# A change to a kernel

A Trainium2 kernel in raw Bass. Each change is traced through the code before it is run; then its result is given, and at the end why.

## The inputs

From the reference program:

~~~python
kernel_name = 'mk_dlrm_tower_d1_rec_r8_a82cc0'
~~~

The reference program's inputs, by name, type and shape:

~~~text
r_dense_features: float32 [2048, 128]
ids: int32 [2048, 26]
tbl_0: float32 [1000, 128]
tbl_1: float32 [1000, 128]
tbl_2: float32 [12500, 128]
tbl_3: float32 [1250, 128]
tbl_4: float32 [125000, 128]
tbl_5: float32 [1250, 128]
tbl_6: float32 [1250, 128]
tbl_7: float32 [1000, 128]
tbl_8: float32 [12500, 128]
tbl_9: float32 [1000, 128]
tbl_10: float32 [12500, 128]
tbl_11: float32 [1000, 128]
tbl_12: float32 [12500, 128]
tbl_13: float32 [1000, 128]
tbl_14: float32 [1000, 128]
tbl_15: float32 [12500, 128]
tbl_16: float32 [1000, 128]
tbl_17: float32 [12500, 128]
tbl_18: float32 [1000, 128]
tbl_19: float32 [1000, 128]
tbl_20: float32 [12500, 128]
tbl_21: float32 [1250, 128]
tbl_22: float32 [12500, 128]
tbl_23: float32 [1000, 128]
tbl_24: float32 [1000, 128]
tbl_25: float32 [1000, 128]
W_top1: float32 [607, 512]
b_top1: float32 [512]
W_top2: float32 [512, 256]
b_top2: float32 [256]
W_top3: float32 [256, 1]
~~~

## The kernel

This version passes the check below.

~~~python
from contextlib import ExitStack
import concourse.bass as bass
from concourse import mybir
F32 = mybir.dt.float32
F32R = mybir.dt.float32r
I32 = mybir.dt.int32
U32 = mybir.dt.uint32
ALU = mybir.AluOpType
ACT = mybir.ActivationFunctionType
P = 128
BATCH = 2048
D = 128
NF = 26
GROUP = 256
NGROUP = BATCH // GROUP
TILES = GROUP // P
NJ, NP = 4, 64
NQ = NP // TILES
SLOTS = 32
VOCAB = [1000, 1000, 12500, 1250, 125000, 1250, 1250, 1000, 12500, 1000, 12500, 1000, 12500,
         1000, 1000, 12500, 1000, 12500, 1000, 1000, 12500, 1250, 12500, 1000, 1000, 1000]
NX = 6
SMALL = 1000
VC = 8
VP = SMALL // VC
PICKED = [f for f in range(NF) if VOCAB[f] == SMALL][:NX]
GATHERED = [f for f in range(NF) if f not in PICKED]
NG = len(GATHERED)
ORDER = GATHERED + PICKED
NPAIR = NF * (NF + 1) // 2
PCH = [(c, min(P, NPAIR - c)) for c in range(0, NPAIR, P)]
OFF = [s * NF - s * (s - 1) // 2 for s in range(NF)]
H1, H2 = 512, 256
M1, M2 = H1 // P, H2 // P
RING = 3
STAGE = 3
HALF = (NX + 1) // 2
TRUNS = [(s, min(4, NG + 1 - s)) for s in range(0, NG + 1, 4)]
TUNITS = [(t, s, n) for t in range(TILES) for s, n in TRUNS]
GUNITS = NP // 4
GTUNITS = [list(range(f, min(f + 4, NF))) for f in range(0, NF, 4)]
PICK_UNITS = [list(range(k, min(k + 2, NX))) for k in range(0, NX, 2)]
FILL = {"G": [0], "GT": [1, 2], "ZT": [3], "L1": [4], "L2": [5], "L3": []}
LATE = 5
MIDDLE = 2
E0, E1, G0, G1, T0, T1, H0, H1B = range(8)
BANK = {("T", u): (E0, E1, T0, T1)[u % 4] for u in range(len(TUNITS))}
BANK |= {("G", u): (G0, G1, H0, H1B)[u % 4] for u in range(GUNITS)}
BANK |= {("GT", u): (T0, T1, G0, G1)[u % 4] for u in range(len(GTUNITS))}
BANK |= {("ZT", 0): G1, ("ZT", 1): T0, ("L1", 0): H0, ("L1", 1): H1B, ("L2", 0): H0, ("L2", 1): H1B, ("L3", 0): H0}
BANK |= {("PICK", u): (E0, E1)[u % 2] for u in range(len(PICK_UNITS))}
USES = list(BANK)
AHEAD = (GUNITS // TILES - 2, GUNITS // TILES - 2)
BEFORE = {use: sum(BANK[o] == BANK[use] for o in USES[:n]) for n, use in enumerate(USES)}
PER_GROUP = [sum(BANK[o] == b for o in USES) for b in range(8)]
EARLY = [sum(BANK[o] == b for o in USES if o[0] == "PICK") for b in range(8)]
FULL_PER_GROUP = [n - early for n, early in zip(PER_GROUP, EARLY)]
def build(nc, dense, idx, rows, gathered_tables, picked_tables, w1p, w1a, w1b, b1, w2, b2, w3,
          ident_in, vid_in, y):
    with ExitStack() as ctx:
        def sb(name, shape, dt=F32):
            return ctx.enter_context(nc.sbuf_tensor(name, shape, dt))
        def sem(name):
            return ctx.enter_context(nc.semaphore(name))
        idx_sb = [sb(f"idx{h}", [P, TILES, NG], U32) for h in (0, 1)]
        dense_sb = [sb(f"dense{h}", [P, TILES, D]) for h in (0, 1)]
        rows_sb = [sb(f"rows{q}", [P, HALF, GROUP], I32) for q in (0, 1)]
        E = sb("E", [P, 2 * TILES, NG, D])
        ET = sb("ET", [P, NP, NJ, SLOTS])
        shared = sb("shared", [P, max(STAGE * VC * D, NP * NF + BATCH)])
        raw = shared[:, 0:STAGE * VC * D].rearrange("p (n m) -> p n m", n=STAGE)
        G = shared[:, 0:NP * NF].rearrange("q (p f) -> q p f", p=NP)
        Z = shared[0:NP, NP * NF:NP * NF + NJ * NPAIR].rearrange("p (j m) -> p j m", j=NJ)
        y_row = shared[NP:NP + 1, NP * NF:NP * NF + BATCH]
        table_hi = sb("table_hi", [P, NX, VC * D], F32R)
        table_lo = sb("table_lo", [P, NX, VC * D], F32R)
        onehot = sb("onehot", [P, RING, VC, GROUP], F32R)
        zT_hi = sb("zT_hi", [P, len(PCH), GROUP], F32R)
        zT_lo = sb("zT_lo", [P, len(PCH), GROUP], F32R)
        xT_hi = sb("xT_hi", [P, GROUP], F32R)
        xT_lo = sb("xT_lo", [P, GROUP], F32R)
        h1T = sb("h1T", [P, M1, GROUP])
        h2T = sb("h2T", [P, M2, GROUP])
        ident = sb("ident", [P, P])
        vid = sb("vid", [P, VC])
        w1p_hi = sb("w1p_hi", [P, len(PCH), H1], F32R)
        w1p_lo = sb("w1p_lo", [P, len(PCH), H1], F32R)
        w1d_hi = sb("w1d_hi", [P, H1], F32R)
        w1d_lo = sb("w1d_lo", [P, H1], F32R)
        w1_raw = E[:, 2 * TILES - 1, :, :].rearrange("p a b -> p (a b)")
        w1p_raw = w1_raw[:, 0:len(PCH) * H1].rearrange("p (c m) -> p c m", c=len(PCH))
        w1a_raw = w1_raw[:, 3 * H1:4 * H1]
        w1b_raw = w1_raw[:, 4 * H1:5 * H1]
        w2_sb = sb("w2_sb", [P, M1, H2])
        w3_sb = sb("w3_sb", [P, M2])
        b1_sb = sb("b1_sb", [P, M1])
        b2_sb = sb("b2_sb", [P, M2])
        bank = [ctx.enter_context(nc.psum_tensor(f"bank_{n}", [P, 512], F32))
                for n in ("E0", "E1", "G0", "G1", "T0", "T1", "H0", "H1")]
        consts_loaded = sem("consts_loaded")
        weights_loaded = sem("weights_loaded")
        w1_loaded = sem("w1_loaded")
        idx_loaded = [sem(f"idx_loaded{h}") for h in (0, 1)]
        dense_loaded = [sem(f"dense_loaded{h}") for h in (0, 1)]
        rows_loaded = [sem(f"rows_loaded{q}") for q in (0, 1)]
        raw_loaded = [sem(f"raw_loaded{n}") for n in range(STAGE)]
        gathered = [[sem(f"gathered{n}_{k}") for k in range(len(TRUNS))] for n in range(2 * TILES)]
        hi_ready = sem("hi_ready")
        lo_ready = sem("lo_ready")
        w1d_sum = sem("w1d_sum")
        w1_hi_ready = sem("w1_hi_ready")
        w1_ready = sem("w1_ready")
        z_hi_ready = sem("z_hi_ready")
        x_lo_ready = sem("x_lo_ready")
        onehot_ready = sem("onehot_ready")
        onehot_used = sem("onehot_used")
        bank_full = [sem(f"bank_full{b}") for b in range(8)]
        bank_empty = [sem(f"bank_empty{b}") for b in range(8)]
        pe_turns = sem("pe_turns")
        pool_turns = sem("pool_turns")
        y_ready = sem("y_ready")
        y_stored = sem("y_stored")
        block = ctx.enter_context(nc.Block())
        def wait_empty(eng, use, i, h):
            b = BANK[use]
            eng.wait_ge(bank_empty[b], i * (2 * PER_GROUP[b]) + (h * PER_GROUP[b] + EARLY[b] + BEFORE[use] + 1))
        def wait_copied(eng, uses, i, h):
            for use in {BANK[u]: u for u in uses}.values():
                b = BANK[use]
                eng.wait_ge(bank_empty[b], i * (2 * PER_GROUP[b]) + (h * PER_GROUP[b] + EARLY[b] + BEFORE[use] + 2))
        def wait_full(eng, use, i, h):
            b = BANK[use]
            n = FULL_PER_GROUP[b]
            eng.wait_ge(bank_full[b], i * (2 * n) + (h * n + BEFORE[use] + 1))
        def picked(i, h, k):
            return i * (2 * NX) + (h * NX + k + 1)
        def group_no(i, h):
            return i * 2 + h
        def et_slots(tile, s, n):
            return ET[:, NQ * tile:NQ * (tile + 1), :, s:s + n].rearrange("d q j f -> d f j q")
        @block.sync
        def _(sync):
            def load_gather_inputs(i, h):
                g = group_no(i, h)
                sync.dma_start(idx_sb[h][:, :, :],
                               idx[bass.ds(g * TILES, TILES), :, :].rearrange("t p f -> p t f")
                               ).then_inc(idx_loaded[h], 16)
                sync.dma_start(dense_sb[h][:, :, :],
                               dense[bass.ds(g * TILES, TILES), :, :].rearrange("t p d -> p t d")
                               ).then_inc(dense_loaded[h], 16)
            def load_rows(i, h, first=False):
                for q in (0, 1):
                    tables = range(q * HALF, min((q + 1) * HALF, NX))
                    if not first:
                        sync.wait_ge(onehot_ready, picked(i, h - 1, tables[-1]))
                    src = rows[:, tables[0]:tables[-1] + 1, bass.ds(group_no(i, h) * GROUP, GROUP)]
                    sync.dma_start(rows_sb[q][:, 0:len(tables), :], src.to_broadcast([P, len(tables), GROUP])
                                   ).then_inc(rows_loaded[q], 16)
            def load_raw(n):
                if n >= STAGE:
                    sync.wait_ge(lo_ready, n - STAGE + 1)
                src = picked_tables[n].rearrange("(p c) d -> p (c d)", c=VC)
                for a, b in ((0, 112), (112, VP)):
                    sync.dma_start(raw[a:b, n % STAGE, :], src[a:b, :]).then_inc(raw_loaded[n % STAGE], 16)
            load_gather_inputs(0, 0)
            load_raw(0)
            load_rows(0, 0, first=True)
            load_raw(1)
            load_raw(2)
            load_gather_inputs(0, 1)
            for n in range(3, NX):
                load_raw(n)
            load_rows(0, 1)
            with sync.Fori(1, NGROUP // 2) as i:
                for h in (0, 1):
                    wait_full(sync, ("T", len(TUNITS) - 1), i - 1, h)
                    load_gather_inputs(i, h)
                    load_rows(i, h)
            sync.wait_ge(y_ready, 1)
            sync.dma_start(y.rearrange("(a s) -> a s", a=1), y_row).then_inc(y_stored, 16)
            sync.wait_ge(y_stored, 16)
        @block.gpsimd
        def _(pool):
            with pool.Fori(0, NGROUP // 2) as i:
                for h in (0, 1):
                    pool.wait_ge(idx_loaded[h], i * 16 + 16)
                    pool.sem_inc(pool_turns, 1)
                    for t in range(TILES):
                        if (h, t) == (1, TILES - 1):
                            pool.wait_ge(w1_ready, 1)
                        for run, (s, n) in enumerate(TRUNS):
                            for table in range(max(s, 1) - 1, s + n - 1):
                                pool.indirect_dma_start(
                                    out=E[:, h * TILES + t, table, :], out_offset=None,
                                    in_=gathered_tables[table],
                                    in_offset=bass.IndirectOffsetOnAxis(ap=idx_sb[h][:, t, table:table + 1], axis=0),
                                ).then_inc(gathered[h * TILES + t][run], 16)
        @block.tensor
        def _(pe):
            def pick(k, i, h, first=False):
                use = ("PICK", k // 2)
                pe.wait_ge(onehot_ready, picked(i, h, k))
                if k % 2 == 0 and not first:
                    wait_empty(pe, use, i, h - 1)
                for c in range(VC):
                    for part in (table_hi, table_lo):
                        last = nc.tensor.matmul(
                            bank[BANK[use]][:, (k % 2) * GROUP:(k % 2 + 1) * GROUP],
                            part[0:VP, k, c * D:(c + 1) * D], onehot[0:VP, k % RING, c, :],
                            start=(c == 0 and part is table_hi), stop=(c == VC - 1 and part is table_lo))
                last.then_inc(onehot_used, 1)
            def fill(stage, i, h, more):
                if more:
                    for k in FILL[stage]:
                        pick(k, i, h + 1)
            def transpose_rows(t, i, h):
                pe.wait_ge(dense_loaded[h], i * 16 + 16)
                for u, (tile, s, n) in enumerate(TUNITS):
                    if tile != t:
                        continue
                    tables = n - (s == 0)
                    pe.wait_ge(gathered[h * TILES + t][s // 4], i * (16 * tables) + 16 * tables)
                    wait_empty(pe, ("T", u), i, h)
                    b = BANK["T", u]
                    for k in range(n):
                        src = dense_sb[h][:, t, :] if s + k == 0 else E[:, h * TILES + t, s + k - 1, :]
                        last = nc.tensor.transpose(bank[b][:, k * P:(k + 1) * P], src, ident[:, :])
                    last.then_inc(bank_full[b], 1)
            def gram(units, i, h):
                for u in units:
                    t, first = divmod(u, GUNITS // TILES)
                    if first == 0:
                        wait_copied(pe, [("T", n) for n, unit in enumerate(TUNITS) if unit[0] == t], i, h)
                    b = BANK["G", u]
                    wait_empty(pe, ("G", u), i, h)
                    for k in range(4):
                        p = 4 * u + k
                        last = nc.tensor.matmul(
                            bank[b][:, k * NJ * NF:(k + 1) * NJ * NF].rearrange("m (j f) -> m j f", j=NJ),
                            ET[:, p, :, :].rearrange("d j s -> d (j s)"), ET[:, p, :, 0:NF],
                            start=True, stop=True)
                    last.then_inc(bank_full[b], 1)
            def group(i, h, more=True):
                transpose_rows(0, i, h)
                gram(range(AHEAD[h]), i, h)
                transpose_rows(1, i, h)
                gram(range(AHEAD[h], GUNITS), i, h)
                fill("G", i, h, more)
                wait_copied(pe, [("G", u) for u in range(GUNITS)], i, h)
                for u, slots in enumerate(GTUNITS):
                    b = BANK["GT", u]
                    wait_empty(pe, ("GT", u), i, h)
                    pe.sem_inc(pe_turns, 1)
                    for k, s in enumerate(slots):
                        last = nc.tensor.transpose(bank[b][0:NP, k * P:(k + 1) * P], G[:, :, s], ident[:, :])
                    last.then_inc(bank_full[b], 1)
                fill("GT", i, h, more)
                wait_copied(pe, [("GT", u) for u in range(len(GTUNITS))], i, h)
                pe.sem_inc(pe_turns, 1)
                for u, chunks in ((0, (0, 1)), (1, (2,))):
                    b = BANK["ZT", u]
                    for c in chunks:
                        c0, n = PCH[c]
                        for j in range(NJ):
                            col = (c - chunks[0]) * GROUP + j * NP
                            last = nc.tensor.transpose(bank[b][0:n, col:col + NP],
                                                       Z[:, j, c0:c0 + n], ident[0:NP, 0:NP])
                    last.then_inc(bank_full[b], 1)
                fill("ZT", i, h, more)
                pe.wait_ge(x_lo_ready, i * 2 + (h + 1))
                wait_copied(pe, [("ZT", 0), ("ZT", 1)], i, h)
                for u in (0, 1):
                    b = BANK["L1", u]
                    for k in (0, 1):
                        m = 2 * u + k
                        out = bank[b][:, k * GROUP:(k + 1) * GROUP]
                        cols = slice(m * P, (m + 1) * P)
                        for n, (w, x) in enumerate(((w1d_hi, xT_hi), (w1d_hi, xT_lo), (w1d_lo, xT_hi))):
                            nc.tensor.matmul(out, w[:, cols], x[:, :], start=(n == 0), stop=False)
                        for c, (c0, n) in enumerate(PCH):
                            for w, z in ((w1p_hi, zT_hi), (w1p_hi, zT_lo), (w1p_lo, zT_hi)):
                                last = nc.tensor.matmul(out, w[0:n, c, cols], z[0:n, c, :], start=False,
                                                        stop=(c == len(PCH) - 1 and w is w1p_lo))
                    last.then_inc(bank_full[b], 1)
                fill("L1", i, h, more)
                wait_copied(pe, [("L1", 0), ("L1", 1)], i, h)
                for u in range(M2):
                    b = BANK["L2", u]
                    for c in range(M1):
                        last = nc.tensor.matmul(bank[b][:, 0:GROUP], w2_sb[:, c, u * P:(u + 1) * P], h1T[:, c, :],
                                                start=(c == 0), stop=(c == M1 - 1))
                    last.then_inc(bank_full[b], 1)
                fill("L2", i, h, more)
                wait_copied(pe, [("L2", 0), ("L2", 1)], i, h)
                b = BANK["L3", 0]
                for c in range(M2):
                    last = nc.tensor.matmul(bank[b][0:1, 0:GROUP], w3_sb[:, c:c + 1], h2T[:, c, :],
                                            start=(c == 0), stop=(c == M2 - 1))
                last.then_inc(bank_full[b], 1)
                fill("L3", i, h, more)
            for k in range(NX):
                pe.wait_ge(lo_ready, k + 1)
                pick(k, 0, 0, first=(k // 2 < 2))
            pe.wait_ge(consts_loaded, 16 * 2)
            pe.wait_ge(weights_loaded, 16 * 4)
            pe.wait_ge(w1_ready, 1)
            with pe.Fori(0, NGROUP // 2 - 1) as i:
                group(i, 0)
                group(i, 1)
            group(NGROUP // 2 - 1, 0)
            group(NGROUP // 2 - 1, 1, more=False)
        @block.scalar
        def _(act):
            def copy_rows(units, i, h):
                for u in units:
                    t, s, n = TUNITS[u]
                    b = BANK["T", u]
                    wait_full(act, ("T", u), i, h)
                    if s == 0:
                        nc.scalar.activation(xT_hi[:, :].rearrange("d (j t q) -> d j t q", j=NJ, t=TILES)[:, :, t, :],
                                             bank[b][:, 0:P].rearrange("d (j q) -> d j q", j=NJ), ACT.Copy)
                    nc.scalar.activation(et_slots(t, s, n),
                                         bank[b][:, 0:n * P].rearrange("d (f j q) -> d f j q", f=n, j=NJ),
                                         ACT.Copy).then_inc(bank_empty[b], 1)
            def copy_picked(unit, i, h):
                ks = PICK_UNITS[unit]
                b = BANK["PICK", unit]
                act.wait_ge(onehot_used, picked(i, h, ks[-1]))
                s, n = NG + 1 + ks[0], len(ks)
                nc.scalar.activation(ET[:, :, :, s:s + n].rearrange("d p j f -> d f j p"),
                                     bank[b][:, 0:n * GROUP].rearrange("d (f j p) -> d f j p", f=n, j=NJ),
                                     ACT.Copy).then_inc(bank_empty[b], 1)
            def fill(stage, i, h, more):
                if more:
                    for unit, ks in enumerate(PICK_UNITS):
                        if ks[-1] in FILL[stage]:
                            copy_picked(unit, i, h + 1)
            def copy_gram(units, i, h):
                for u in units:
                    b = BANK["G", u]
                    wait_full(act, ("G", u), i, h)
                    for j in range(NJ):
                        src = bank[b][32 * j:32 * j + 32, 0:4 * NJ * NF].rearrange("m (k j f) -> m k j f", k=4, j=NJ)
                        last = nc.scalar.activation(G[32 * j:32 * j + 32, 4 * u:4 * u + 4, :], src[:, :, j, :],
                                                    ACT.Copy)
                    last.then_inc(bank_empty[b], 1)
            def group(i, h, more=True):
                even = [u for u in range(len(TUNITS)) if u % 2 == 0]
                copy_rows([u for u in even if TUNITS[u][0] == 0], i, h)
                copy_gram(range(AHEAD[h]), i, h)
                copy_rows([u for u in even if TUNITS[u][0] == 1], i, h)
                copy_gram(range(AHEAD[h], GUNITS), i, h)
                fill("G", i, h, more)
                for u, slots in enumerate(GTUNITS):
                    b = BANK["GT", u]
                    wait_full(act, ("GT", u), i, h)
                    for k, s in enumerate(slots):
                        src = bank[b][0:NP, k * P:(k + 1) * P].rearrange("p (j f) -> p j f", j=NJ)
                        last = nc.scalar.activation(Z[:, :, OFF[s]:OFF[s] + NF - s], src[:, :, s + 1:NF + 1], ACT.Copy)
                    last.then_inc(bank_empty[b], 1)
                fill("GT", i, h, more)
                wait_full(act, ("ZT", 0), i, h)
                nc.scalar.activation(zT_hi[:, 0:2, :], bank[BANK["ZT", 0]][:, :].rearrange("m (c s) -> m c s", c=2),
                                     ACT.Copy).then_inc(z_hi_ready, 1)
                wait_full(act, ("ZT", 1), i, h)
                n = PCH[2][1]
                nc.scalar.activation(zT_hi[0:n, 2, :], bank[BANK["ZT", 1]][0:n, 0:GROUP], ACT.Copy
                                     ).then_inc(z_hi_ready, 1)
                fill("ZT", i, h, more)
                b = BANK["L1", 0]
                wait_full(act, ("L1", 0), i, h)
                for m in (0, 1):
                    last = nc.scalar.activation(h1T[:, m, :], bank[b][:, m * GROUP:(m + 1) * GROUP], ACT.Relu,
                                                bias=b1_sb[:, m:m + 1])
                last.then_inc(bank_empty[b], 1)
                fill("L1", i, h, more)
                b = BANK["L2", 0]
                wait_full(act, ("L2", 0), i, h)
                nc.scalar.activation(h2T[:, 0, :], bank[b][:, 0:GROUP], ACT.Relu,
                                     bias=b2_sb[:, 0:1]).then_inc(bank_empty[b], 1)
                fill("L2", i, h, more)
                b = BANK["L3", 0]
                wait_full(act, ("L3", 0), i, h)
                out = y_row[:, bass.ds(group_no(i, h) * GROUP, GROUP)]
                nc.scalar.activation(out.rearrange("a (t j q) -> a j t q", t=TILES, j=NJ),
                                     bank[b][0:1, 0:GROUP].rearrange("a (j t q) -> a j t q", j=NJ, t=TILES),
                                     ACT.Copy).then_inc(bank_empty[b], 1)
                fill("L3", i, h, more)
            act.dma_start(vid[:, :], vid_in).then_inc(consts_loaded, 16)
            act.dma_start(ident[:, :], ident_in).then_inc(consts_loaded, 16)
            for b in range(8):
                act.sem_inc(bank_empty[b], 1)
            act.dma_start(b1_sb[:, :], b1).then_inc(weights_loaded, 16)
            act.dma_start(b2_sb[:, :], b2).then_inc(weights_loaded, 16)
            act.dma_start(w3_sb[:, :], w3).then_inc(weights_loaded, 16)
            for n in range(NX):
                act.wait_ge(raw_loaded[n % STAGE], 32 * (n // STAGE + 1))
                nc.scalar.activation(table_hi[0:VP, n, :], raw[0:VP, n % STAGE, :], ACT.Copy).then_inc(hi_ready, 1)
                if n == 1:
                    act.dma_start(w1p_raw[:, 0:2, :], w1p[0:2 * P, :].rearrange("(c p) m -> p c m", p=P)
                                  ).then_inc(w1_loaded, 16)
                    act.dma_start(w1p_raw[0:PCH[2][1], 2, :], w1p[2 * P:NPAIR, :]).then_inc(w1_loaded, 16)
                    act.dma_start(w1a_raw, w1a).then_inc(w1_loaded, 16)
                    act.dma_start(w1b_raw, w1b).then_inc(w1_loaded, 16)
                    act.dma_start(w2_sb[:, :, :], w2.rearrange("(c p) m -> p c m", p=P)).then_inc(weights_loaded, 16)
                if n == NX - 2:
                    act.wait_ge(w1_loaded, 16 * 4)
                    nc.scalar.activation(w1p_hi[:, 0:2, :], w1p_raw[:, 0:2, :], ACT.Copy).then_inc(w1_hi_ready, 1)
                    nc.scalar.activation(w1p_hi[0:PCH[2][1], 2, :], w1p_raw[0:PCH[2][1], 2, :], ACT.Copy
                                         ).then_inc(w1_hi_ready, 1)
                    act.wait_ge(w1d_sum, 1)
                    nc.scalar.activation(w1d_hi[:, :], w1a_raw, ACT.Copy).then_inc(w1_hi_ready, 1)
                for unit, ks in enumerate(PICK_UNITS):
                    if ks[-1] == n - 1:
                        copy_picked(unit, 0, 0)
            copy_picked(len(PICK_UNITS) - 1, 0, 0)
            with act.Fori(0, NGROUP // 2 - 1) as i:
                group(i, 0)
                group(i, 1)
            group(NGROUP // 2 - 1, 0)
            group(NGROUP // 2 - 1, 1, more=False)
            wait_copied(act, [("L3", 0)], NGROUP // 2 - 1, 1)
            act.sem_inc(y_ready, 1)
        @block.vector
        def _(dve):
            def make_onehot(k, i, h, first=False):
                q = k // HALF
                if k % HALF == 0:
                    dve.wait_ge(rows_loaded[q], i * 32 + 16 * (h + 1))
                if k >= RING:
                    dve.wait_ge(onehot_used, picked(i, h, k - RING))
                elif not first:
                    dve.wait_ge(onehot_used, picked(i, h - 1, k + RING if k + RING < NX else k))
                for c in range(VC):
                    last = nc.vector.tensor_scalar(onehot[0:VP, k % RING, c, :], rows_sb[q][0:VP, k % HALF, :],
                                                   vid[0:VP, c:c + 1], None, op0=ALU.is_equal)
                last.then_inc(onehot_ready, 1)
            def copy_rows(units, i, h):
                for u in units:
                    t, s, n = TUNITS[u]
                    b = BANK["T", u]
                    wait_full(dve, ("T", u), i, h)
                    if s == 0:
                        nc.vector.tensor_copy(xT_hi[:, :].rearrange("d (j t q) -> d j t q", j=NJ, t=TILES)[:, :, t, :],
                                              bank[b][:, 0:P].rearrange("d (j q) -> d j q", j=NJ))
                    nc.vector.tensor_copy(et_slots(t, s, n),
                                          bank[b][:, 0:n * P].rearrange("d (f j q) -> d f j q", f=n, j=NJ)
                                          ).then_inc(bank_empty[b], 1)
            def group(i, h, more=True):
                copy_rows([u for u in range(len(TUNITS)) if u % 2 and TUNITS[u][0] == 0], i, h)
                if more:
                    for k in range(MIDDLE):
                        make_onehot(k, i, h + 1)
                copy_rows([u for u in range(len(TUNITS)) if u % 2 and TUNITS[u][0] == 1], i, h)
                wait_copied(dve, [("T", u) for u, (_, s, _) in enumerate(TUNITS) if s == 0], i, h)
                nc.vector.tensor_tensor(xT_lo[:, :].rearrange("d (j p) -> d j p", j=NJ),
                                        ET[:, :, :, 0].rearrange("d p j -> d j p"),
                                        xT_hi[:, :].bitcast(F32).rearrange("d (j p) -> d j p", j=NJ),
                                        op=ALU.subtract).then_inc(x_lo_ready, 1)
                if more:
                    for k in range(MIDDLE, LATE):
                        make_onehot(k, i, h + 1)
                for u, (c0, c1, n) in enumerate(((0, 2, P), (2, 3, PCH[2][1]))):
                    b = BANK["ZT", u]
                    dve.wait_ge(z_hi_ready, i * 4 + (2 * h + u + 1))
                    nc.vector.tensor_tensor(zT_lo[0:n, c0:c1, :],
                                            bank[b][0:n, 0:(c1 - c0) * GROUP].rearrange("m (c s) -> m c s", c=c1 - c0),
                                            zT_hi[0:n, c0:c1, :].bitcast(F32),
                                            op=ALU.subtract).then_inc(bank_empty[b], 1)
                if more:
                    for k in range(LATE, NX):
                        make_onehot(k, i, h + 1)
                b = BANK["L1", 1]
                wait_full(dve, ("L1", 1), i, h)
                for m in (2, 3):
                    last = nc.vector.tensor_scalar(h1T[:, m, :], bank[b][:, (m - 2) * GROUP:(m - 1) * GROUP],
                                                   b1_sb[:, m:m + 1], 0.0, op0=ALU.add, op1=ALU.max)
                last.then_inc(bank_empty[b], 1)
                b = BANK["L2", 1]
                wait_full(dve, ("L2", 1), i, h)
                nc.vector.tensor_scalar(h2T[:, 1, :], bank[b][:, 0:GROUP], b2_sb[:, 1:2], 0.0,
                                        op0=ALU.add, op1=ALU.max).then_inc(bank_empty[b], 1)
            nc.vector.memset(ET[:, :, :, NF + 1:SLOTS], 0.0)
            dve.wait_ge(consts_loaded, 32)
            for n in range(NX):
                if n == NX - 1:
                    dve.wait_ge(w1_loaded, 16 * 4)
                    nc.vector.tensor_tensor(w1a_raw, w1a_raw, w1b_raw, op=ALU.add).then_inc(w1d_sum, 1)
                    dve.wait_ge(w1_hi_ready, 3)
                    nc.vector.tensor_tensor(w1p_lo[:, 0:2, :], w1p_raw[:, 0:2, :], w1p_hi[:, 0:2, :].bitcast(F32),
                                            op=ALU.subtract)
                    m = PCH[2][1]
                    nc.vector.tensor_tensor(w1p_lo[0:m, 2, :], w1p_raw[0:m, 2, :], w1p_hi[0:m, 2, :].bitcast(F32),
                                            op=ALU.subtract)
                    nc.vector.tensor_tensor(w1d_lo[:, :], w1a_raw, w1d_hi[:, :].bitcast(F32),
                                            op=ALU.subtract).then_inc(w1_ready, 1)
                make_onehot(n, 0, 0, first=True)
                dve.wait_ge(hi_ready, n + 1)
                nc.vector.tensor_tensor(table_lo[0:VP, n, :], raw[0:VP, n % STAGE, :],
                                        table_hi[0:VP, n, :].bitcast(F32), op=ALU.subtract).then_inc(lo_ready, 1)
            with dve.Fori(0, NGROUP // 2 - 1) as i:
                group(i, 0)
                group(i, 1)
            group(NGROUP // 2 - 1, 0)
            group(NGROUP // 2 - 1, 1, more=False)
def _pair_row(a, b):
    f, g = min(a, b), max(a, b)
    return D + NF + f * (2 * NF - f - 1) // 2 + g - f - 1
def kernel(**inputs):
    import numpy as np
    import concourse.bacc as bacc
    from concourse.bass_utils import run_bass_kernel_spmd
    ids = np.ascontiguousarray(inputs["ids"])
    w1 = np.ascontiguousarray(inputs["W_top1"])
    order = [D + f for f in ORDER]
    for a in range(NF):
        order += [_pair_row(ORDER[a], ORDER[b]) for b in range(a + 1, NF)]
    vid = (VC * np.arange(P)[:, None] + np.arange(VC)[None, :]).astype(np.float32)
    host = {
        "dense": np.ascontiguousarray(inputs["r_dense_features"]).reshape(BATCH // P, P, D),
        "idx": np.ascontiguousarray(ids[:, GATHERED]).reshape(BATCH // P, P, NG),
        "rows": np.ascontiguousarray(ids[:, PICKED].T.reshape(NX, NGROUP, TILES, NJ, NQ).transpose(0, 1, 3, 2, 4)
                                     ).reshape(1, NX, BATCH),
        "w1p": np.ascontiguousarray(w1[order]),
        "w1a": np.ascontiguousarray(w1[:D]),
        "w1b": np.ascontiguousarray(w1[-D:]),
        "b1": np.ascontiguousarray(np.asarray(inputs["b_top1"]).reshape(M1, P).T),
        "w2": np.ascontiguousarray(inputs["W_top2"]),
        "b2": np.ascontiguousarray(np.asarray(inputs["b_top2"]).reshape(M2, P).T),
        "w3": np.ascontiguousarray(np.asarray(inputs["W_top3"]).reshape(M2, P).T),
        "ident": np.eye(P, dtype=np.float32),
        "vid": vid,
    }
    for f in range(NF):
        host[f"tbl_{f}"] = np.ascontiguousarray(inputs[f"tbl_{f}"])
    nc = bacc.Bacc("TRN2", target_bir_lowering=False, num_devices=1)
    ap = {k: nc.dram_tensor(f"in_{k}", a.shape, mybir.dt.from_np(a.dtype), kind="ExternalInput").ap()
          for k, a in host.items()}
    y = nc.dram_tensor("y", (BATCH,), F32, kind="ExternalOutput").ap()
    build(nc, ap["dense"], ap["idx"].bitcast(U32), ap["rows"],
          [ap[f"tbl_{f}"] for f in GATHERED], [ap[f"tbl_{f}"] for f in PICKED],
          ap["w1p"], ap["w1a"], ap["w1b"], ap["b1"], ap["w2"], ap["b2"], ap["w3"], ap["ident"], ap["vid"], y)
    r = run_bass_kernel_spmd(nc, [{f"in_{k}": a for k, a in host.items()}], core_ids=[0])
    return r.results[0]["y"].reshape(BATCH, 1)
~~~

## The check

Each version is built for the chip and then run in the instruction-level simulator with its race detector on. The run must end, and the outputs must be finite and agree with the reference within bounds. A version can fail by a data race, a semaphore race, a deadlock, NaN or inf, wrong values, a read of memory that it has not written, or a refusal by the build. The simulator fills memory that was never written with NaN and refuses most reads of bytes that still belong to an earlier tile.

## Change 1, to the kernel above

~~~diff
--- before.py
+++ after.py
@@ -16,7 +16,8 @@
 TILES = GROUP // P
 NJ, NP = 4, 64
 NQ = NP // TILES
-SLOTS = 32
+SLOTS = NF + 1
+ROWS = NJ * SLOTS - 1
 VOCAB = [1000, 1000, 12500, 1250, 125000, 1250, 1250, 1000, 12500, 1000, 12500, 1000, 12500,
          1000, 1000, 12500, 1000, 12500, 1000, 1000, 12500, 1250, 12500, 1000, 1000, 1000]
 NX = 6
@@ -69,7 +70,7 @@
         ET = sb("ET", [P, NP, NJ, SLOTS])
         shared = sb("shared", [P, max(STAGE * VC * D, NP * NF + BATCH)])
         raw = shared[:, 0:STAGE * VC * D].rearrange("p (n m) -> p n m", n=STAGE)
-        G = shared[:, 0:NP * NF].rearrange("q (p f) -> q p f", p=NP)
+        G = shared[0:ROWS, 0:NP * NF].rearrange("q (p f) -> q p f", p=NP)
         Z = shared[0:NP, NP * NF:NP * NF + NJ * NPAIR].rearrange("p (j m) -> p j m", j=NJ)
         y_row = shared[NP:NP + 1, NP * NF:NP * NF + BATCH]
         table_hi = sb("table_hi", [P, NX, VC * D], F32R)
@@ -236,8 +237,8 @@
                     for k in range(4):
                         p = 4 * u + k
                         last = nc.tensor.matmul(
-                            bank[b][:, k * NJ * NF:(k + 1) * NJ * NF].rearrange("m (j f) -> m j f", j=NJ),
-                            ET[:, p, :, :].rearrange("d j s -> d (j s)"), ET[:, p, :, 0:NF],
+                            bank[b][0:ROWS, k * NJ * NF:(k + 1) * NJ * NF].rearrange("m (j f) -> m j f", j=NJ),
+                            ET[:, p, :, :].rearrange("d j s -> d (j s)")[:, 1:], ET[:, p, :, 0:NF],
                             start=True, stop=True)
                     last.then_inc(bank_full[b], 1)
             def group(i, h, more=True):
@@ -252,7 +253,8 @@
                     wait_empty(pe, ("GT", u), i, h)
                     pe.sem_inc(pe_turns, 1)
                     for k, s in enumerate(slots):
-                        last = nc.tensor.transpose(bank[b][0:NP, k * P:(k + 1) * P], G[:, :, s], ident[:, :])
+                        last = nc.tensor.transpose(bank[b][0:NP, k * NJ * SLOTS:k * NJ * SLOTS + ROWS],
+                                                   G[:, :, s], ident[0:ROWS, 0:ROWS])
                     last.then_inc(bank_full[b], 1)
                 fill("GT", i, h, more)
                 wait_copied(pe, [("GT", u) for u in range(len(GTUNITS))], i, h)
@@ -339,10 +341,10 @@
                 for u in units:
                     b = BANK["G", u]
                     wait_full(act, ("G", u), i, h)
-                    for j in range(NJ):
-                        src = bank[b][32 * j:32 * j + 32, 0:4 * NJ * NF].rearrange("m (k j f) -> m k j f", k=4, j=NJ)
-                        last = nc.scalar.activation(G[32 * j:32 * j + 32, 4 * u:4 * u + 4, :], src[:, :, j, :],
-                                                    ACT.Copy)
+                    for j in reversed(range(NJ)):
+                        rows = SLOTS * j + NF
+                        src = bank[b][0:rows, 0:4 * NJ * NF].rearrange("m (k j f) -> m k j f", k=4, j=NJ)
+                        last = nc.scalar.activation(G[0:rows, 4 * u:4 * u + 4, :], src[:, :, j, :], ACT.Copy)
                     last.then_inc(bank_empty[b], 1)
             def group(i, h, more=True):
                 even = [u for u in range(len(TUNITS)) if u % 2 == 0]
@@ -355,8 +357,8 @@
                     b = BANK["GT", u]
                     wait_full(act, ("GT", u), i, h)
                     for k, s in enumerate(slots):
-                        src = bank[b][0:NP, k * P:(k + 1) * P].rearrange("p (j f) -> p j f", j=NJ)
-                        last = nc.scalar.activation(Z[:, :, OFF[s]:OFF[s] + NF - s], src[:, :, s + 1:NF + 1], ACT.Copy)
+                        src = bank[b][0:NP, k * NJ * SLOTS:(k + 1) * NJ * SLOTS].rearrange("p (j f) -> p j f", j=NJ)
+                        last = nc.scalar.activation(Z[:, :, OFF[s]:OFF[s] + NF - s], src[:, :, s:NF], ACT.Copy)
                     last.then_inc(bank_empty[b], 1)
                 fill("GT", i, h, more)
                 wait_full(act, ("ZT", 0), i, h)
@@ -480,7 +482,6 @@
                 wait_full(dve, ("L2", 1), i, h)
                 nc.vector.tensor_scalar(h2T[:, 1, :], bank[b][:, 0:GROUP], b2_sb[:, 1:2], 0.0,
                                         op0=ALU.add, op1=ALU.max).then_inc(bank_empty[b], 1)
-            nc.vector.memset(ET[:, :, :, NF + 1:SLOTS], 0.0)
             dve.wait_ge(consts_loaded, 32)
             for n in range(NX):
                 if n == NX - 1:
~~~

### Trace

1. The hunks, in order.
   - Constants: `SLOTS` goes from 32 to 27, and `ROWS = NJ * SLOTS - 1` is 107. `ET` becomes `[128, 64, 4, 27]`.
   - `G` view: `shared[0:107, 0:1664]` in place of all 128 partitions.
   - `gram`: output `bank[b][0:107, ...]`, stationary operand `ET[...]` flattened and cut by `[:, 1:]`. Banks G0, G1, H0, H1B.
   - GT transposes: block pitch 108 in place of 128, width 107, identity `[0:107, 0:107]`. Banks T0, T1, G0, G1.
   - `copy_gram`: four ScalarE copies, j descending, each from partition 0 to `rows = 27*j + 26`, into `G`.
   - GT copy: source pitch 108, columns `s:NF` in place of `s+1:NF+1`.
   - The vector `memset` of the pad slots is removed.

2. Are all 27 slots written before `gram`? NG is 20, so `TRUNS` has starts 0, 4, 8, 12, 16, 20 with lengths 4, 4, 4, 4, 4, 1. These fill slots 0 to 20. `copy_picked` writes `s = NG + 1 + ks[0]`: 21-22, 23-24, 25-26. That is 27 slots with no pad. The removed memset covered slots 27 to 31, which no longer exist, and it carried no increment, so no wait loses its source. Closed.

3. Gram operand shapes. The flattened `j s` axis has 108 elements and `[:, 1:]` leaves 107, contiguous. The moving operand is `ET[:, p, :, 0:NF]`, 4 x 26 = 104 columns at pitch 27. The output is 107 partitions by 104 columns. For k = 3 the columns are 312 to 415, inside the 512 of one bank. The odd first element starts 4 bytes in, which the Trainium skill's SBUF page permits for fp32 (a multiple of the element size). M = 107 fits the array from partition 0. `ET` is plain F32, not F32R. Legal.

4. Row meaning. Output row r is flat slot r + 1, so slot s of block j sits on row 27j + s - 1. For j = 0, slots 1 to 26 are rows 0 to 25. Row 26 is slot 0 of j = 1, rows 27 to 52 are its slots 1 to 26. Row 53 is slot 0 of j = 2, rows 54 to 79 its others. Row 80 is slot 0 of j = 3, rows 81 to 106 its others. Only slot 0 of j = 0 is dropped, and slot 0 is needed only as a column.

5. `copy_gram`. j = 3 copies rows 0 to 106 of column block 3. j = 2 overwrites rows 0 to 79 with block 2. j = 1 overwrites 0 to 52, j = 0 overwrites 0 to 25. The final contents are 0-25 block 0, 26-52 block 1, 53-79 block 2, 80-106 block 3. Each needed row holds its own diagonal block, and all 107 rows are finite. Every access starts at partition 0, so no unaligned start appears. Source `[rows, 4, 26]` matches destination `[rows, 4, 26]`.

6. Do the overlapping writes need an order? The four activations write the same bytes of `G`, back to back on ScalarE, with no wait between them; the only increment is on `last`. This is write after write on one engine. The PSUM page states that ScalarE queues are strict FIFO. The measured hazard on the VectorE page is a same-engine read after write: a statistic or a tail read stale (for ScalarE, an accumulator output used as the next `scale`). None of the four copies reads `G`; they read PSUM. Elements stream in order through the same pipeline and each later copy walks the same free pattern over fewer partitions, so a later write trails the earlier one for any byte. The Trainium skill does not say that two such writes can land reversed, nor does it guarantee that they cannot; ACTIVATEs overlap by about 93 ns. The kernel already depends on the final activation's increment standing for the earlier three, since PE reads all of `G` after that one count. What remains is whether the race detector treats same-engine write after write as unordered. The printed code has no other ScalarE instance to settle it. This stays as the open risk.

7. Semaphore counts. `last.then_inc(bank_empty[b], 1)` still fires once per unit, now on j = 0, the final instruction issued. `BANK`, `PER_GROUP`, `BEFORE` are untouched. There is no new wait or increment, so no deadlock and no semaphore race arises. Closed.

8. GT transposes. The input `G[:, :, s]` is `[107, 64]`, identity `[107, 107]`, output `[64, 107]` at columns 108k to 108k + 106. For k = 3 that is 324 to 430, inside the bank. All 107 rows are written in step 5, so no NaN enters. `wait_copied(pe, [("G", u) ...])` precedes the read.

9. GT copies. The source view spans 108k to 108k + 107, split into 4 x 27. The last column of each block, 108k + 107, is never written by the transpose. Does the read reach it? It takes `[:, :, s:NF]`, so f runs s to 25; the highest column is 3*27 + 25 = 106. The stale column stays unread.

10. Pair meaning and counts. For s = 0 the read covers f = 0 to 25, slots 1 to 26: 26 values, `OFF[0]` = 0. For s = 12 it covers f = 12 to 25, slots 13 to 26: 14 values = NF - 12. For s = 25 it is f = 25, slot 26: one value. Previously f = s+1 to 26 named those same slots at pitch 32. The values and the `Z` layout agree.

11. `shared` overlaps. `G` takes columns 0 to 1663 on partitions 0 to 106. `Z` starts at column 1664, and `y_row` at 1664 on partition 64. `G` stays disjoint from both. The overlay on `raw` is older than `G`: the first `copy_gram` needs PE past `w1_ready` and every `lo_ready`, so all reads of `raw` are done.

12. Reuse of `G` across groups. The next group's first `copy_gram` on ScalarE follows that engine's own `wait_full` on every GT unit, which PE increments after its reads of `G`. The larger row ranges do not outrun that. The picked copies for the next group still come after `gram` finishes, as every `fill` on ScalarE comes after `copy_gram`.

13. Weighing. Layout, indices, finiteness, bank limits and counts all close. The riskiest new access is the overlapping write of `G[0:rows, 4u:4u+4, :]` by consecutive activations. It is carried by the in-order ScalarE queue, with `last.then_inc(bank_empty[b], 1)` handing the final contents to PE. The forecast is a pass, with a data race report on those writes as the chief alternative.

Verdict before the run: it passes the check (chance of passing: 66 in 100).

### Result

The version failed with a data race.

~~~text
RaceCondition: Single-core race (core 0)
WRITE(shared) without proper synchronization with prior op WRITE(shared) which is Activation instruction #27, but this WRITE is only synchronized with Activation instructions through #26.
Prior Instruction I-2175 : ACT Activation wait:S[bank_full2]>=R[Activation_tmp_2166] out=[dt.float32@shared_set:[[3712, 107], [1, 104]]] in=[dt.float32@bank_G0_set+78:[[512, 107], [104, 4], [1, 26]], 0, 1, 0] func=ActivationFunctionType.Copy 
Current Instruction I-2176 : ACT Activation out=[dt.float32@shared_set:[[3712, 80], [1, 104]]] in=[dt.float32@bank_G0_set+52:[[512, 80], [104, 4], [1, 26]], 0, 1, 0] func=ActivationFunctionType.Copy 
~~~

## Trying a fix

Step 6 left this open. I-2175 is the j = 3 copy (107 rows, source +78) and I-2176 the j = 2 copy (80 rows, +52), sharing bytes of `G`; the latter is synchronized through #26, not #27. Each of the three overlaps needs a completion wait.

~~~diff
--- before.py
+++ after.py
@@ -118,4 +118,5 @@
         bank_full = [sem(f"bank_full{b}") for b in range(8)]
         bank_empty = [sem(f"bank_empty{b}") for b in range(8)]
+        gram_layered = sem("gram_layered")
         pe_turns = sem("pe_turns")
         pool_turns = sem("pool_turns")
@@ -345,5 +346,10 @@
                         rows = SLOTS * j + NF
                         src = bank[b][0:rows, 0:4 * NJ * NF].rearrange("m (k j f) -> m k j f", k=4, j=NJ)
+                        if j < NJ - 1:
+                            n = GUNITS * (NJ - 1)
+                            act.wait_ge(gram_layered, i * (2 * n) + (h * n + u * (NJ - 1) + NJ - 1 - j))
                         last = nc.scalar.activation(G[0:rows, 4 * u:4 * u + 4, :], src[:, :, j, :], ACT.Copy)
+                        if j > 0:
+                            last.then_inc(gram_layered, 1)
                     last.then_inc(bank_empty[b], 1)
             def group(i, h, more=True):
~~~

Copies j = 3, 2 and 1 each increment `gram_layered`, and the next copy waits for that count, so every overwrite follows the completed earlier write. Each group adds 16 * 3 = 48, each iteration 96, and the total is 384. Every increment is issued after the preceding wait, and `bank_empty` counts stay unchanged. The remaining risks are the larger semaphore total and a later fault in the 107-row transposes that the first race hid. Chance of passing: 85 in 100.

The patched version passed the check.

The run confirms that the three completion waits per unit cure the race with the narrower layout intact; it was made in the simulator, not on a chip. The four nested ranges overlap in six pairs, not three, and the chain of three waits orders them all. Each wait is for a write that the next copy overwrites, but it also holds every later ScalarE instruction behind that write. The 107-row transposes showed no second fault.

## Why change 1 failed

A ScalarE write that overlaps an earlier ScalarE write needs to be ordered after that write's completion; the rule comes from the message. The order may run through another engine: the next group's `copy_gram` overwrites `G` after ScalarE has waited for PE's transposes, which had waited for the earlier copies. Before the change, the four copies wrote `G[32 * j:32 * j + 32, ...]`, disjoint partitions, which needed no order among themselves.

Harm on a chip is unclear: the Trainium skill's PSUM page gives ScalarE a strict FIFO queue, while its VectorE page measures stale same-engine reads after writes.

The trace in hindsight. Step 6 reached the deciding place and left it as "the open risk", but argued for safety on an unproved ground: "a later write trails the earlier one for any byte". That was inferred from FIFO issue and streaming order, and neither gives a completion edge.

Step 6 also leaned on the final increment standing for the earlier three copies. That serves PE, which reads `G` after the last copy; it does not order the copies among themselves. Step 5's "final contents" assumed that same order.

The code held a hint: `wait_copied(act, [("L3", 0)], NGROUP // 2 - 1, 1)` makes ScalarE wait for its own copy before `act.sem_inc(y_ready, 1)`, though there a sequencer increment follows. Step 13 named the race as the main alternative, yet ranked it below a pass, because it took the overlap to be "carried by the in-order ScalarE queue". The layout in steps 3, 4, 8 and 9 holds.

To carry over. When a change turns disjoint writes by one engine other than TensorE into overlapping ones, compare the exact partition and column ranges and find the semaphore wait, direct or through another engine, or the explicit drain that puts the later write after the earlier one's completion; queue order did not satisfy this checker.
